# A change to a kernel

A Trainium2 kernel in raw Bass. Each change is traced through the code before it is run; then its result is given, and at the end why.

## The inputs

The reference program's inputs, by name, type and shape:

~~~text
L0_attn_inputs: float32 [1, 2048, 128]
L0_attn_Wq: float32 [128, 128]
L0_attn_bq: float32 [128]
L0_attn_Wk: float32 [128, 128]
L0_attn_bk: float32 [128]
L0_attn_Wv: float32 [128, 128]
L0_attn_bv: float32 [128]
L0_attn_Wo: float32 [128, 128]
L0_attn_bo: float32 [128]
L0_ffn_in_proj_w: float32 [384, 128]
L0_ffn_in_proj_b: float32 [384]
L0_ffn_out_proj_w: float32 [128, 128]
L0_ffn_out_proj_b: float32 [128]
L0_ffn_gate_w: float32 [8, 128]
L0_ffn_gate_b: float32 [8]
L0_ffn_expert_w: float32 [8, 128, 128]
L0_ffn_expert_b: float32 [8, 128]
L0_ffn_ln1_w: float32 [128]
L0_ffn_ln1_b: float32 [128]
L0_ffn_ln2_w: float32 [128]
L0_ffn_ln2_b: float32 [128]
L1_attn_norm_w: float32 [128]
L1_attn_in_proj_w: float32 [772, 128]
L1_attn_conv_w: float32 [512, 4]
L1_attn_conv_b: float32 [512]
L1_attn_dt_bias: float32 [4]
L1_attn_A_log: float32 [4]
L1_attn_D: float32 [4]
L1_attn_ssm_norm_w: float32 [256]
L1_attn_out_proj_w: float32 [128, 256]
L1_attn_post_norm_w: float32 [128]
L1_attn_gate_w: float32 [344, 128]
L1_attn_up_w: float32 [344, 128]
L1_attn_down_w: float32 [128, 344]
L1_ffn_gate_w: float32 [16, 128]
L1_ffn_expert_bias: float32 [16]
L1_ffn_w_gate: float32 [16, 128, 128]
L1_ffn_w_up: float32 [16, 128, 128]
L1_ffn_w_down: float32 [16, 128, 128]
L1_ffn_shared_gate_w: float32 [128, 128]
L1_ffn_shared_up_w: float32 [128, 128]
L1_ffn_shared_down_w: float32 [128, 128]
~~~

## The kernel

This version passes the check below. Parts that the changes do not touch are left out, as marked.

~~~python
from contextlib import ExitStack
import numpy as np
import concourse.bass as bass
from concourse import mybir
F32 = mybir.dt.float32
BF16 = mybir.dt.bfloat16
ALU = mybir.AluOpType
ACT = mybir.ActivationFunctionType
AX_X = mybir.AxisListType.X
P = 128
S = 2048
E = 128
NT = S // P
NB = S // 512
H = 16
D = E // H
SCALE = float(D) ** -0.5
HG = 4
NG = H // HG
NEG = -1.0e30
PAIRS = [(a, b) for a in range(3) for b in range(3)]
SCORE_ROWS = len(PAIRS) * D
OP_ROWS = 96
SHIFT_ROW = OP_ROWS - 3
NE = 8
# ... lines 26 to 62 left out
for _name, _n in (("ident", P), ("mask_qk", P), ("mask_kq", P), ("upto", P), ("after", P), ("ones", P),
# ... lines 64 to 67 left out
class Core:
    def __init__(self, nc):
        self.nc, self.sems = nc, []
    def sem(self, name):
        self.sems.append(self.nc.alloc_semaphore(name=name))
        return self.sems[-1]
# ... lines 74 to 77 left out
    def sb(self, ctx, name, shape, dt=F32):
        return ctx.enter_context(self.nc.sbuf_tensor(name, shape, dt))
# ... lines 80 to 95 left out
def load_stage(g, aps):
# ... lines 97 to 99 left out
    g.parts_dram = nc.dram_tensor("qk_parts", (2, 3, P, S), BF16, kind="Internal").ap()
    with nc.Block() as block:
        @block.sync
        def _(sp):
            sp.dma_start(g.X[:], aps["x"].rearrange("(t p) e -> p t e", p=P)).then_inc(loaded, 16)
            sp.dma_start(g.K[:], aps["consts"]).then_inc(loaded, 16)
            sp.dma_start(g.C[:], aps["cols"]).then_inc(loaded, 16)
            sp.dma_start(g.R[:], aps["rows"].partition_broadcast(P)).then_inc(loaded, 16)
            sp.dma_start(g.W[:], aps["weights"]).then_inc(loaded, 16)
            sp.wait_ge(loaded, 80)
        @block.gpsimd
        def _(pool):
            pool.memset(g.half[:], -0.5).then_inc(const_ready, 1)
# ... lines 113 to 118 left out
def project_stage(g, pre, wq, wk, wv, bq, bk, bv, rope):
    nc = g.nc
    with ExitStack() as ctx:
        XT = g.sb(ctx, pre + "XT", [P, S])
        XR = g.sb(ctx, pre + "XR", [P, NT, E]) if rope else None
        XRT = g.sb(ctx, pre + "XRT", [P, S]) if rope else XT
        SN = g.sb(ctx, pre + "SN", [P, NT, E]) if rope else None
        CS = g.sb(ctx, pre + "CS", [P, NT, E]) if rope else None
        QKF = g.sb(ctx, pre + "QKF", [P, 2, S])
        parts = g.sb(ctx, pre + "parts", [P, 2, 3, S], BF16)
# ... lines 129 to 135 left out
        v_ps, v_sb = g.sem(pre + "v_ps"), g.sem(pre + "v_sb")
        sent = g.sem(pre + "parts_sent")
        with nc.Block() as block:
            @block.sync
            def _(sp):
                if rope:
                    sp.dma_start(CS[:], g.aps["rope_cos"].rearrange("(t p) e -> p t e", p=P)).then_inc(trig, 16)
                    sp.dma_start(SN[:], g.aps["rope_sin"].rearrange("(t p) e -> p t e", p=P)).then_inc(trig, 16)
                for w in range(2):
                    for c in range(3):
                        if c < 2:
                            sp.wait_ge(high, 2 * w + c + 1)
                        else:
                            sp.wait_ge(rest, 2 * w + 2)
                        sp.dma_start(g.parts_dram[w, c], parts[:, w, c, :]).then_inc(sent, 16)
                sp.wait_ge(sent, 6 * 16)
            @block.tensor
            def _(pe):
                for t in range(NT):
                    pe.transpose(ps[:, t // 4, P * (t % 4):P * (t % 4) + P], g.X[:, t, :],
                                 g.k("ident")).then_inc(xt_ps, 1)
                if rope:
                    pe.wait_ge(roped, 3)
                    for t in range(NT):
                        pe.transpose(ps[:, 4 + t // 4, P * (t % 4):P * (t % 4) + P], XR[:, t, :],
                                     g.k("ident")).then_inc(xrt_ps, 1)
                    pe.wait_ge(xrt_sb, NB)
                pe.wait_ge(xt_sb, NB)
                for w, wt in ((0, wq), (1, wk)):
                    for b in range(NB):
                        pe.matmul(ps[:, 4 * w + b, :], g.w(wt), XRT[:, 512 * b:512 * b + 512],
                                  start=True, stop=True).then_inc(qk_ps, 1)
                pe.wait_ge(qk_sb, 1)
                for t in range(NT):
                    pe.matmul(ps[:, t // 4, P * (t % 4):P * (t % 4) + P], XT[:, P * t:P * t + P],
                              g.w(wv), start=True, stop=True).then_inc(v_ps, 1)
            @block.scalar
            def _(act):
                for b in range(NB):
                    act.wait_ge(xt_ps, 4 * b + 4)
                    nc.scalar.copy(XT[:, 512 * b:512 * b + 512], ps[:, b, :]).then_inc(xt_sb, 1)
                if rope:
                    for b in range(NB):
                        act.wait_ge(xrt_ps, 4 * b + 4)
                        nc.scalar.copy(XRT[:, 512 * b:512 * b + 512], ps[:, 4 + b, :]).then_inc(xrt_sb, 1)
                for w, bias in ((0, bq), (1, bk)):
                    act.wait_ge(qk_ps, NB * (w + 1))
                    nc.scalar.activation(QKF[:, w, :], ps[:, 4 * w:4 * w + 4, :], ACT.Identity,
                                         bias=g.c(bias)).then_inc(qk_sb, 1)
                for w in range(2):
                    act.wait_ge(qk_sb, w + 1)
                    nc.scalar.copy(parts[:, w, 0, :], QKF[:, w, :]).then_inc(high, 1)
                    act.wait_ge(rest, 2 * w + 1)
                    nc.scalar.copy(parts[:, w, 1, :], QKF[:, w, :]).then_inc(high, 1)
            @block.vector
            def _(dve):
                if rope:
                    dve.wait_ge(trig, 32)
                    pair = g.X[:].rearrange("p t (i two) -> p (t i) two", two=2)
                    sw = XR[:].rearrange("p t (i two) -> p (t i) two", two=2)
                    sn = SN[:].rearrange("p t (i two) -> p (t i) two", two=2)
                    dve.tensor_tensor(sw[:, :, 0:1], pair[:, :, 1:2], sn[:, :, 0:1], ALU.mult)
                    dve.tensor_tensor(sw[:, :, 1:2], pair[:, :, 0:1], sn[:, :, 1:2],
                                      ALU.mult).then_inc(roped, 1)
                    dve.tensor_tensor(CS[:], g.X[:], CS[:], ALU.mult).then_inc(roped, 1)
                    dve.wait_ge(roped, 2)
                    dve.tensor_tensor(XR[:], XR[:], CS[:], ALU.add).then_inc(roped, 1)
                for w in range(2):
                    dve.wait_ge(high, 2 * w + 1)
                    dve.tensor_tensor(QKF[:, w, :], QKF[:, w, :], parts[:, w, 0, :],
                                      ALU.subtract).then_inc(rest, 1)
                    dve.wait_ge(high, 2 * w + 2)
                    dve.tensor_tensor(parts[:, w, 2, :], QKF[:, w, :], parts[:, w, 1, :],
                                      ALU.subtract).then_inc(rest, 1)
                dve.wait_ge(v_ps, NT)
                dve.tensor_tensor(g.V[:], ps[:, 0:4, :].rearrange("p b (q e) -> p (b q) e", e=E),
                                  over_tiles(g.r(bv)), ALU.add).then_inc(v_sb, 1)
def attention_stage(g, pre, causal):
    nc = g.nc
    UNITS = 2 * NB
# ... lines 216 to 222 stand in the diff
        return 4 * (u % NB) + x // HG + 1 if causal else NT
# ... lines 224 to 240 stand in the diff
        QA = [g.sb(ctx, f"{pre}QA{i}", [OP_ROWS, HG, S], BF16) for i in range(2)]
        KA = [g.sb(ctx, f"{pre}KA{i}", [OP_ROWS, HG, S], BF16) for i in range(2)]
        VA = [g.sb(ctx, f"{pre}VA{i}", [P, NT, HG, 32]) for i in range(2)]
# ... lines 244 to 257 stand in the diff
        q_scores, q_read = g.sem(pre + "query_scores"), g.sem(pre + "query_scores_read")
        folded, split = g.sem(pre + "maxima_folded"), g.sem(pre + "maxima_split")
        part_step = g.sem(pre + "part_step")
        m_in = [g.sem(f"{pre}max_rows_in{i}") for i in range(2)]
        k_scores = g.sem(pre + "key_scores")
        exp_done = g.sem(pre + "exp_done")
        pv_done = g.sem(pre + "pv_done")
        ot_done = g.sem(pre + "ot_done")
        NLOAD = 2 * 3
        ROWS_UNIT = 16 * 3
        def rows_sent(it, u):
            return 16 + ROWS_UNIT * (it * (UNITS // 2) + u // 2 + 1)
        def op_loads(sp, par, group):
            by_group = g.parts_dram.rearrange("w c (n d j) t -> n w c d (j t)", n=NG, j=HG)
            parts = by_group[bass.ds(group, 1)].rearrange("o w c d x -> (o w) c d x")
            for a in range(3):
                rows = slice(3 * D * a, 3 * D * a + 3 * D)
                sp.dma_start(QA[par][rows, :, :].rearrange("r j t -> r (j t)"),
                             parts[0, a].unsqueeze(0).to_broadcast([3, D, HG * S])).then_inc(ld[par], 16)
                sp.dma_start(KA[par][rows, :, :].rearrange("r j t -> r (j t)"), parts[1]).then_inc(ld[par], 16)
        with nc.Block() as block:
# ... lines 279 to 295 stand in the diff
                    pool.tensor_copy(VA[par][:, :, :, 0:D], one).then_inc(v_ready, 1)
                copy_v(0, 0)
                copy_v(1, 1)
                with pool.Fori(0, TURNS) as it:
                    pool.wait_ge(pv_done, it * STEPS + STEPS // 2 + 2)
                    pool.sem_inc(copies_started, 1)
                    copy_v(0, 2 - 2 * it)
                    pool.wait_ge(pv_done, it * STEPS + STEPS + 2)
                    pool.sem_inc(copies_started, 1)
                    copy_v(1, 3 - 2 * it)
            @block.sync
# ... lines 307 to 317 stand in the diff
                    sp.wait_ge(split, it * UNITS + u + 1)
# ... lines 319 to 339 stand in the diff
                    par, q, j = (u // NB) % 2, x // HG, x % HG
                    qt = 4 * (u % NB) + q
                    if u % NB == 0 and x == 0 and c0 == 0:
                        pe.wait_ge(ld[par], 16 * NLOAD * (it + 1 + u // UNITS))
                    a, b = chunks(u, x)[c0]
                    if k >= 2:
                        pe.wait_ge(q_read, it * SLOTS_TURN + k - 1)
                    for c in range(a, b, 4):
                        e = min(b, c + 4)
                        diag = causal and e == qt + 1
                        mm = pe.matmul(ps1[:, k % 2, P * (c - a):P * (e - a)],
                                       QA[par][0:SHIFT_ROW, j, P * qt:P * qt + P],
                                       KA[par][0:SHIFT_ROW, j, P * c:P * e], start=True, stop=not diag)
                        if diag:
                            mm = pe.matmul(ps1[:, k % 2, P * (e - 1 - a):P * (e - a)], g.identb[:],
                                           g.mask_qk[:], start=False, stop=True)
                    mm.then_inc(q_scores, 1)
                def turn(it, k, u):
                    pe.wait_ge(q_read, it * SLOTS_TURN + k - 1)
                    pe.wait_ge(folded, it * UNITS + u + 1)
                    for q in range(4):
# ... lines 361 to 378 stand in the diff
                    if n < RING:
                        pe.wait_ge(exp_done, it * EXPS + RING)
                    else:
                        pe.wait_ge(exp_done, it * EXPS + n + 1)
                    lo = max(0, P * (s - 4 * i)) if causal else 0
                    diag = causal and s >= 4 * i
                    mm = pe.matmul(ps2[:, n % RING, lo:512], KA[par][:, j, P * s:P * s + P],
                                   QA[par][:, j, 512 * i + lo:512 * i + 512], start=True, stop=not diag)
                    if diag:
                        mm = pe.matmul(ps2[:, n % RING, lo:lo + P], g.identb[:], g.mask_kq[:],
                                       start=False, stop=True)
                    mm.then_inc(k_scores, 1)
                def sum_step(it, u, s, st):
                    par, i = (u // NB) % 2, u % NB
                    pe.wait_ge(exp_done, it * EXPS + RING + HG * (st + 1))
                    if s == 0:
                        pe.wait_ge(ot_done, it * UNITS + u + 1)
                        if i == 0:
                            pe.wait_ge(v_ready, it * 2 + par + 1)
                    lo = max(0, P * (s - 4 * i)) if causal else 0
                    for j in range(HG):
                        mm = pe.matmul(psO[32 * j:32 * j + 32, lo:512], VA[par][:, s, j, :],
                                       probs[:, st % 2, j, lo:512], start=(s == 0),
# ... lines 402 to 425 stand in the diff
                            st += 1
                    sum_step(it, *last)
            @block.scalar
            def _(act):
                def copy_out(it, u, st):
                    act.wait_ge(pv_done, it * STEPS + st + 2)
                    group = 2 * it + u // NB
                    dst = g.OT[:, bass.ds(group, 1), 512 * (u % NB):512 * (u % NB) + 512]
                    nc.scalar.copy(dst.rearrange("p o t -> p (o t)"), psO[:]).then_inc(ot_done, 1)
                act.nop().then_inc(exp_done, RING)
                act.nop().then_inc(ot_done, 1)
                with act.Fori(0, TURNS) as it:
                    st = 0
                    for u in range(UNITS):
                        for s in range(key_tiles(u)):
                            lo = max(0, P * (s - 4 * (u % NB))) if causal else 0
                            act.wait_ge(pv_done, it * STEPS + st + 1)
                            for j in range(HG):
                                n = HG * st + j
                                act.wait_ge(k_scores, it * EXPS + n + 1)
                                nc.scalar.activation(probs[:, st % 2, j, lo:512], ps2[:, n % RING, lo:512],
                                                     ACT.Exp, scale=SCALE).then_inc(exp_done, 1)
                            if s == 0 and u:
                                copy_out(it, u - 1, st)
                            st += 1
                    copy_out(it, UNITS - 1, st)
            @block.vector
            def _(dve):
                def fold(it, k, u):
                    dve.wait_ge(q_read, it * SLOTS_TURN + k)
                    if len(chunks(u, 0)) == 2:
                        ins = dve.tensor_reduce(neg_max[:, u % 2, :], part_max[:, u % 2, :, :], AX_X,
                                                ALU.max, negate=True)
                    else:
                        ins = dve.tensor_scalar(neg_max[:, u % 2, :], part_max[:, u % 2, :, 0], -1.0, None,
                                                ALU.mult)
                    ins.then_inc(folded, 1)
                def parts(it, k, u):
                    dve.wait_ge(q_scores, it * SLOTS_TURN + k + 1)
                    dve.wait_ge(m_in[u % 2], rows_sent(it, u) - ROWS_UNIT)
                    row = ps1[0:HG, k % 2, 0:512]
                    dve.tensor_copy(mrow[:, u % 2, 0, :], row).then_inc(part_step, 1)
                    dve.wait_ge(part_step, 2 * (it * UNITS + u) + 1)
                    dve.tensor_tensor(mrest[:], row, mrow[:, u % 2, 0, :], ALU.subtract).then_inc(q_read, 1)
                    dve.wait_ge(q_read, it * SLOTS_TURN + k + 1)
                    dve.tensor_copy(mrow[:, u % 2, 1, :], mrest[:]).then_inc(part_step, 1)
                    dve.wait_ge(part_step, 2 * (it * UNITS + u) + 2)
                    dve.tensor_tensor(mrow[:, u % 2, 2, :], mrest[:], mrow[:, u % 2, 1, :],
                                      ALU.subtract).then_inc(split, 1)
                    return k + 1
                def maxima_work(it, k, work):
                    for w in work:
                        if w[0] == "fold":
                            fold(it, k, w[1])
# ... lines 480 to 498 stand in the diff
        A = g.sb(ctx, pre + "A", [P, NT, E])
        AT = g.sb(ctx, pre + "AT", [P, S])
        inv = g.sb(ctx, pre + "inv", [P, NT, H])
        ps = ctx.enter_context(nc.psum_tensor(pre + "out_ps", [P, 8, 512], F32))
        o_ps, inv_done, a_done = g.sem(pre + "o_ps"), g.sem(pre + "inv_done"), g.sem(pre + "a_done")
        at_ps, at_sb = g.sem(pre + "at_ps"), g.sem(pre + "at_sb")
        y_ps, bias_in, y_done = g.sem(pre + "y_ps"), g.sem(pre + "bias_in"), g.sem(pre + "y_done")
        with nc.Block() as block:
            @block.tensor
            def _(pe):
                for t in range(NT):
                    if t >= 8:
                        pe.wait_ge(a_done, (t - 8) // 4 + 1)
                    for n in range(NG):
                        mm = pe.transpose(ps[:, t % 8, P * n:P * n + P], g.OT[:, n, P * t:P * t + P],
                                          g.k("ident"))
                    mm.then_inc(o_ps, 1)
                for t in range(NT):
                    pe.wait_ge(a_done, max(t // 4 + 1, 3 if t < 8 else 4))
                    pe.transpose(ps[:, t // 4, P * (t % 4):P * (t % 4) + P], A[:, t, :],
                                 g.k("ident")).then_inc(at_ps, 1)
                for t in range(NT):
                    pe.wait_ge(at_sb, t // 4 + 1)
                    pe.matmul(ps[:, 4 + t // 4, P * (t % 4):P * (t % 4) + P], AT[:, P * t:P * t + P],
                              g.w(wo), start=True, stop=True).then_inc(y_ps, 1)
            @block.scalar
            def _(act):
                for b in range(NB):
                    act.wait_ge(at_ps, 4 * b + 4)
                    nc.scalar.copy(AT[:, 512 * b:512 * b + 512], ps[:, b, :]).then_inc(at_sb, 1)
            @block.gpsimd
            def _(pool):
                pool.tensor_tensor(g.Y[:], g.X[:], over_tiles(g.r(bo)), ALU.add).then_inc(bias_in, 1)
            @block.vector
            def _(dve):
                for b in range(NB):
                    dve.wait_ge(o_ps, 4 * b + 4)
                    heads = ps[:, 4 * (b % 2):4 * (b % 2) + 4, :].rearrange("p q (h w) -> p (q h) w", w=32)
                    r = inv[:, 4 * b:4 * b + 4, :].rearrange("p q h -> p (q h)")
                    dve.reciprocal(r, heads[:, :, D]).then_inc(inv_done, 1)
                    dve.wait_ge(inv_done, b + 1)
                    dve.tensor_tensor(A[:, 4 * b:4 * b + 4, :].rearrange("p q (h d) -> p (q h) d", d=D),
                                      heads[:, :, 0:D], over_cols(r, D), ALU.mult).then_inc(a_done, 1)
                dve.wait_ge(y_ps, NT)
                dve.wait_ge(bias_in, 1)
                dve.tensor_tensor(g.Y[:], g.Y[:], ps[:, 4:8, :].rearrange("p b (q e) -> p (b q) e", e=E),
                                  ALU.add).then_inc(y_done, 1)
def norm_ops(g, ctx, pre, block, start, start_at, eps, weight=None, bias=None, out=None):
    nc = g.nc
    out = g.X if out is None else out
    sums = g.sb(ctx, pre + "sums", [P, NT])
    sq = g.sb(ctx, pre + "sq", [P, NT, E])
    var = g.sb(ctx, pre + "var", [P, NT])
    mean_done, centred, squared = g.sem(pre + "mean_done"), g.sem(pre + "centred"), g.sem(pre + "squared")
    var_done, rstd_done, normed = g.sem(pre + "var_done"), g.sem(pre + "rstd_done"), g.sem(pre + "normed")
    halves = [(0, NT // 2), (NT // 2, NT)]
    with g.nc.Block() as block:
        @block.vector
        def _(dve):
            for a, b in halves:
                dve.tensor_reduce(sums[:, a:b], g.Y[:, a:b, :], AX_X, ALU.add).then_inc(mean_done, 1)
            for n, (a, b) in enumerate(halves):
                dve.wait_ge(mean_done, n + 1)
                dve.scalar_tensor_tensor(out=g.Y[:, a:b, :], in0=over_cols(sums[:, a:b], E), scalar=-1.0 / E,
                                         in1=g.Y[:, a:b, :], op0=ALU.mult, op1=ALU.add).then_inc(centred, 1)
            for n, (a, b) in enumerate(halves):
                dve.wait_ge(squared, n + 1)
                dve.tensor_reduce(var[:, a:b], sq[:, a:b, :], AX_X, ALU.add).then_inc(var_done, 1)
                dve.wait_ge(var_done, 3 * n + 1)
                dve.tensor_scalar(var[:, a:b], var[:, a:b], 1.0 / E, eps, ALU.mult, ALU.add).then_inc(var_done, 1)
                dve.wait_ge(rstd_done, n + 1)
                dve.tensor_tensor(out[:, a:b, :], g.Y[:, a:b, :], over_cols(var[:, a:b], E),
                                  ALU.mult).then_inc(var_done, 1)
            if weight:
                dve.wait_ge(var_done, 6)
                dve.tensor_tensor(out[:], out[:], over_tiles(g.r(weight)), ALU.mult).then_inc(normed, 1)
                dve.wait_ge(normed, 1)
                dve.tensor_tensor(out[:], out[:], over_tiles(g.r(bias)), ALU.add).then_inc(normed, 1)
        @block.scalar
        def _(act):
            for n, (a, b) in enumerate(halves):
# ... lines 580 to 582 left out
        def _(pool):
            for n, (a, b) in enumerate(halves):
                pool.wait_ge(var_done, 3 * n + 2)
                pool.tensor_tensor(var[:, a:b], var[:, a:b], g.half[:, a:b], ALU.pow).then_inc(rstd_done, 1)
def norm_stage(g, pre, eps=1e-5, weight=None, bias=None, out=None):
    with ExitStack() as ctx:
        norm_ops(g, ctx, pre, None, None, None, eps, weight, bias, out)
def transpose_ops(g, src, ps, done, wait=None):
# ... lines 591 to 593 left out
def experts2_stage(g):
    nc = g.nc
    with ExitStack() as ctx:
        X1T = g.sb(ctx, "e2_X1T", [P, S])
# ... lines 598 to 602 left out
        first = g.sb(ctx, "e2_first", [P, NT])
        comb = g.sb(ctx, "e2_comb", [P, NT, NE])
        combT = g.sb(ctx, "e2_combT", [NE, S])
# ... lines 606 to 613 left out
        with nc.Block() as block:
            @block.sync
            def _(sp):
                sp.dma_start(eb[:], g.aps["expert_b"]).then_inc(eb_in, 16)
            @block.tensor
            def _(pe):
# ... lines 620 to 634 left out
                for t in range(NT):
# ... lines 636 to 641 left out
                    for half in range(2):
                        pe.matmul(ps[:, 2 * (t % 4) + half, :], X1T[:, P * t:P * t + P],
                                  g.w("fe")[:, 512 * half:512 * half + 512],
# ... lines 645 to 656 left out
            def _(dve):
# ... lines 658 to 665 left out
                then(dve.tensor_reduce(best[:], gates[:], AX_X, ALU.max))
                then(dve.tensor_tensor(gates[:], gates[:], over_cols(best[:], NE), ALU.subtract))
                dve.wait_ge(exps, 1)
                then(dve.tensor_reduce(first[:], gates[:], AX_X, ALU.add))
                then(dve.reciprocal(best[:], first[:]))
                then(dve.tensor_tensor(gates[:], gates[:], over_cols(best[:], NE), ALU.mult))
                left_now = gates
                for i in range(2):
                    then(dve.tensor_reduce(best[:], left_now[:], AX_X, ALU.max))
                    then(dve.tensor_tensor(mark[:], left_now[:], over_cols(best[:], NE), ALU.is_equal))
                    then(dve.tensor_tensor(mark[:], mark[:], over_tiles(g.k("rank")), ALU.mult))
                    then(dve.tensor_reduce(first[:], mark[:], AX_X, ALU.max))
                    if i == 0:
                        then(dve.tensor_tensor(pick[:, 0], mark[:], over_cols(first[:], NE), ALU.is_equal))
# ... lines 680 to 682 left out
                then(dve.tensor_tensor(pick[:, 1], mark[:], over_cols(first[:], NE), ALU.is_equal))
# ... lines 684 to 707 left out
def rms_transposed(g, ctx, pre, block_engines, src, width, weights, dstT, ps, eps=1e-6):
# ... lines 709 to 721 left out
    def dve(eng):
        eng.wait_ge(squared, 1)
        eng.tensor_reduce(ss[:], sq[:], AX_X, ALU.add).then_inc(summed, 1)
# ... lines 725 to 730 left out
    def pool(eng):
        eng.wait_ge(summed, 2)
        eng.tensor_tensor(ss[:], ss[:], g.half[:], ALU.pow).then_inc(rstd, 1)
# ... lines 734 to 740 left out
def ssm_in_stage(g, m):
    nc = g.nc
    with ExitStack() as ctx:
        UT = g.sb(ctx, "si_UT", [P, 1, S])
        pad = g.sb(ctx, "si_pad", [P, 2, CONV - 1 + S])
# ... lines 746 to 752 left out
        with nc.Block() as block:
# ... lines 754 to 788 left out
            def _(act):
# ... lines 790 to 794 left out
                for n in range(4):
# ... lines 796 to 798 left out
                    nc.scalar.copy(pad[:, n % 2, CONV - 1:CONV - 1 + S], ps[:, 4 * (n % 2):4 * (n % 2) + 4, :])\
# ... lines 800 to 806 left out
                for k in range(12):
# ... lines 808 to 810 left out
                    dst = m.xtok[:, 4 * b:4 * b + 4, P * n:P * n + P] if n < 2 else m.btok[:, 4 * b:4 * b + 4, :]
                    nc.scalar.copy(dst, src).then_inc(x_sb, 1)
            @block.vector
            def _(dve):
                rdve(dve)
                for n in range(4):
                    dve.wait_ge(moved, n + 1)
                    dve.tensor_scalar(m.xbc[:, n, :], pad[:, n % 2, CONV - 1:CONV - 1 + S],
                                      g.c("mconv", CONV * n + CONV - 1), g.c("mconvb", n),
                                      ALU.mult, ALU.add).then_inc(conv, 1)
                    for k in range(CONV - 1):
                        dve.wait_ge(conv, 4 * n + k + 1)
                        dve.scalar_tensor_tensor(out=m.xbc[:, n, :], in0=pad[:, n % 2, k:k + S],
# ... lines 824 to 830 left out
def ssm_stage(g, m):
    nc = g.nc
    C = NT
    with ExitStack() as ctx:
# ... lines 835 to 856 left out
        with nc.Block() as block:
# ... lines 858 to 867 left out
            def _(pe):
                pe.wait_ge(step, 10)
                for n, name in enumerate(("upto", "after", "ones")):
# ... lines 871 to 873 left out
                def first(c):
# ... lines 875 to 898 left out
                first(0)
                for c in range(C):
                    if c + 1 < C:
                        first(c + 1)
# ... lines 903 to 993 left out
def ssm_out_stage(g, m):
    nc = g.nc
    with ExitStack() as ctx:
        YT = g.sb(ctx, "so_YT", [P, 2, S])
# ... lines 998 to 1022 left out
def mlp_stage(g):
    nc = g.nc
    rows = [min(P, INTER - P * n) for n in range(3)]
    with ExitStack() as ctx:
        NTt = g.sb(ctx, "ml_NT", [P, 1, S])
        hid = g.sb(ctx, "ml_hid", [P, 3, S])
# ... lines 1029 to 1033 left out
        with nc.Block() as block:
            @block.sync
            def _(sp):
                sp.dma_start(g.XW[:], g.aps["experts"]).then_inc(g.experts_in, 16)
                sp.dma_start(g.sel[:], g.aps["select"]).then_inc(g.experts_in, 16)
# ... lines 1039 to 1042 left out
            def _(act):
                ract(act)
                for i, (n, b) in enumerate(steps):
# ... lines 1046 to 1050 left out
            def _(pe):
                rpe(pe)
                pe.wait_ge(t_sb, NB)
                for i, (n, b) in enumerate(steps):
# ... lines 1055 to 1069 left out
            def _(dve):
# ... lines 1071 to 1073 left out
                for i, (n, b) in enumerate(steps):
# ... lines 1075 to 1083 left out
def experts8_stage(g):
# ... lines 1085 to 1087 left out
    with ExitStack() as ctx:
        XT = g.sb(ctx, "e8_XT", [P, S])
        YT = g.sb(ctx, "e8_YT", [P, S])
# ... lines 1091 to 1094 left out
        total = g.sb(ctx, "e8_total", [P, NT])
        rest = g.sb(ctx, "e8_rest", [RE, S])
        cparts = g.sb(ctx, "e8_cparts", [96, S], BF16)
# ... lines 1098 to 1108 left out
        with nc.Block() as block:
# ... lines 1110 to 1172 left out
            def _(dve):
# ... lines 1174 to 1190 left out
                then(dve.tensor_reduce(total[:], score[:], AX_X, ALU.add))
                then(dve.reciprocal(total[:], total[:]))
                then(dve.tensor_scalar(total[:], total[:], ROUTE_SCALE, None, ALU.mult))
                then(dve.tensor_tensor(score[:], score[:], over_cols(total[:], RE), ALU.mult))
# ... lines 1195 to 1226 left out
def layers(nc, aps, out):
    with ExitStack() as ctx:
        g = Core(nc)
        g.aps = aps
# ... lines 1231 to 1239 left out
        g.half = g.sb(ctx, "minus_half", [P, NT])
        load_stage(g, aps)
        def attention(pre, causal, *names):
            with ExitStack() as actx:
                g.V = g.sb(actx, pre + "V", [P, NT, E])
                project_stage(g, pre, *names[:6], rope=causal)
                if STOP == pre + "proj":
                    return
                g.OT = g.sb(actx, pre + "OT", [P, NG, S])
                attention_stage(g, pre, causal)
# ... lines 1250 to 1252 left out
                if not causal:
# ... lines 1254 to 1264 left out
                def _(sp):
                    sp.dma_start(out.rearrange("o (t p) e -> p (o t) e", p=P), (src or g.X)[:]).then_inc(out_sent, 16)
                    sp.wait_ge(out_sent, 16)
        attention("a_", False, "wq", "wk", "wv", "bq", "bk", "bv", "wo", "bo")
        if STOP and STOP.startswith("a_"):
            return finish()
        attention("f_", True, "fq", "fk", "fv", "fbq", "fbk", "fbv", "fo", "fbo")
        if STOP and STOP.startswith("f_"):
            return finish()
        g.recycle()
        with ExitStack() as mctx:
            m = Mamba()
            m.dt = g.sb(mctx, "m_dt", [P, NT, MH])
            m.xbc = g.sb(mctx, "m_xbc", [P, 4, S])
            m.z = g.sb(mctx, "m_z", [P, NT, DI])
            m.xtok = g.sb(mctx, "m_xtok", [P, NT, DI])
            m.btok = g.sb(mctx, "m_btok", [P, NT, NS])
            ssm_in_stage(g, m)
            m.xs = g.sb(mctx, "m_xs", [P, NT, DI])
            ssm_stage(g, m)
            ssm_out_stage(g, m)
            if STOP == "m_":
                return finish(g.Y)
        with ExitStack() as xctx:
            g.XW = g.sb(xctx, "experts_w", [P, X_N])
            g.sel = g.sb(xctx, "select", [96, RE * P])
            g.experts_in = g.sem("experts_in")
            mlp_stage(g)
            norm_stage(g, "m_n")
            if STOP == "n_":
                return finish()
            experts8_stage(g)
            norm_stage(g, "x_n")
        return finish()
def host_layout(inputs):
    f = {k: np.asarray(v) for k, v in inputs.items()}
    a, m, r = "L0_attn_", "L1_attn_", "L1_ffn_"
    fw = f["L0_ffn_in_proj_w"]
    mw = f[m + "in_proj_w"]
    order = np.arange(E).reshape(NG, HG, D).transpose(0, 2, 1).reshape(E)
    down = np.zeros((3 * P, E), np.float32)
    down[:INTER] = f[m + "down_w"].T
    parts = {
        "wq": f[a + "Wq"][:, order], "wk": f[a + "Wk"][:, order], "wv": f[a + "Wv"], "wo": f[a + "Wo"],
        "fq": fw[0:E][order].T, "fk": fw[E:2 * E][order].T, "fv": fw[2 * E:].T, "fo": f["L0_ffn_out_proj_w"].T,
        "fg": f["L0_ffn_gate_w"].T, "fe": f["L0_ffn_expert_w"].transpose(2, 0, 1).reshape(E, NE * E),
        "mxbc": mw[DI:2 * DI + 2 * NS].T, "mzdt": np.concatenate([mw[0:DI], mw[2 * DI + 2 * NS:]]).T,
        "mo": f[m + "out_proj_w"].T.reshape(2, P, E).transpose(1, 0, 2).reshape(P, 2 * E),
        "mg": f[m + "gate_w"].T, "mu": f[m + "up_w"].T,
        "md": down.reshape(3, P, E).transpose(1, 0, 2).reshape(P, 3 * E), "rg": f[r + "gate_w"].T,
    }
    weights = np.ascontiguousarray(np.concatenate([parts[n] for n in W_COLS], axis=1))
    fb = f["L0_ffn_in_proj_b"]
    cols = {
        "bq": f[a + "bq"][order, None], "bk": f[a + "bk"][order, None], "fbq": fb[0:E][order, None],
        "fbk": fb[E:2 * E][order, None], "mnorm": f[m + "norm_w"][:, None],
        "mconv": f[m + "conv_w"].reshape(4, P, CONV).transpose(1, 0, 2).reshape(P, 4 * CONV),
        "mconvb": f[m + "conv_b"].reshape(4, P).T, "mssm": f[m + "ssm_norm_w"].reshape(2, P).T,
        "mpost": f[m + "post_norm_w"][:, None],
    }
    rows = {
        "bv": f[a + "bv"], "bo": f[a + "bo"], "fbv": fb[2 * E:], "fbo": f["L0_ffn_out_proj_b"],
        "ln1w": f["L0_ffn_ln1_w"], "ln1b": f["L0_ffn_ln1_b"], "ln2w": f["L0_ffn_ln2_w"],
        "ln2b": f["L0_ffn_ln2_b"], "fgb": f["L0_ffn_gate_b"], "dtb": f[m + "dt_bias"],
        "alog": f[m + "A_log"], "dskip": f[m + "D"], "ebias": f[r + "expert_bias"],
    }
    stack = lambda e, s, order: np.concatenate([f[r + e], f[r + s][None]]).transpose(order).reshape(P, -1)
    experts = {
        "gate": stack("w_gate", "shared_gate_w", (2, 0, 1)), "up": stack("w_up", "shared_up_w", (2, 0, 1)),
        "down": stack("w_down", "shared_down_w", (2, 0, 1)),
    }
    i = np.arange(P)
    consts = {
        "ident": np.eye(P), "mask_qk": np.where(i[None, :] > i[:, None], NEG, 0.0),
        "mask_kq": np.where(i[:, None] > i[None, :], NEG, 0.0),
        "upto": i[:, None] <= i[None, :], "after": i[:, None] > i[None, :], "ones": np.ones((P, P)),
        "rank": np.tile(np.arange(NE, 0, -1), (P, 1)),
    }
    inv = (1.0 / 10000.0 ** (np.arange(0, D, 2, dtype=np.float32) / D)).astype(np.float32)
    angle = (np.arange(S, dtype=np.float32)[:, None] * inv[None, :]).astype(np.float32).astype(np.float64)
# ... lines 1345 to 1350 stand in the diff
        "weights": weights, "cols": np.concatenate([cols[n] for n in C_COLS], axis=1),
        "rows": np.concatenate([rows[n] for n in R_COLS]),
        "experts": np.ascontiguousarray(np.concatenate([experts[n] for n in X_COLS], axis=1)),
# ... lines 1354 to 1359 stand in the diff
    import concourse.bacc as bacc
    from concourse.bass_utils import run_bass_kernel_spmd
    nc = bacc.Bacc("TRN2", target_bir_lowering=False, num_devices=1)
    arrays = {f"in_{n}": a for n, a in host_layout(inputs).items()}
    aps = {n[3:]: nc.dram_tensor(n, a.shape, mybir.dt.from_np(a.dtype), kind="ExternalInput").ap()
           for n, a in arrays.items()}
    out = nc.dram_tensor("out", (1, S, E), F32, kind="ExternalOutput").ap()
    layers(nc, aps, out)
    result = run_bass_kernel_spmd(nc, [arrays], core_ids=[0])
    return result.results[0]["out"]
~~~

## The check

Each version is built for the chip and then run in the instruction-level simulator with its race detector on. The run must end, and the outputs must be finite and agree with the reference within bounds. A version can fail by a data race, a semaphore race, a deadlock, NaN or inf, wrong values, a read of memory that it has not written, or a refusal by the build. The simulator fills memory that was never written with NaN and refuses most reads of bytes that still belong to an earlier tile.

## Change 1, to the kernel above

~~~diff
--- before.py
+++ after.py
@@ -216,7 +216,6 @@
     TURNS = NG // 2
     RING = 3
     PRING = 2 * HG
-    AHEAD = 16 if causal else 6
     def key_tiles(u):
         return 4 * (u % NB) + 4 if causal else NT
     def item_tiles(u, x):
@@ -224,17 +223,43 @@
     def chunks(u, x):
         n = item_tiles(u, x)
         return [(a, min(n, a + 8)) for a in range(0, n, 8)]
-    def maxima(first, last):
-        out = [("item", first, x) for x in range(AHEAD if first else 0, 16)] + [("fold", first)]
-        out += [("item", last, x) for x in range(2)] + [("turn", first)]
-        return out + [("item", last, x) for x in range(2, AHEAD)]
-    def slots(work):
-        return sum(len(chunks(w[1], w[2])) if w[0] == "item" else w[0] == "turn" for w in work)
-    before = maxima(0, 1)
-    during = [maxima(u + 1, u + 2) for u in range(UNITS)]
-    SLOTS_BEFORE = slots(before)
-    SLOTS_TURN = sum(slots(w) for w in during)
+    def stream(units):
+        out = []
+        for u in range(units):
+            items = [("item", u, x, c) for x in range(16) for c in range(len(chunks(u, x)))]
+            out += items[:2] + ([("turn", u - 1)] if u else []) + items[2:] + [("fold", u)]
+        return out
+    def cost(w):
+        if w[0] == "item":
+            a, b = chunks(w[1], w[2])[w[3]]
+            return P * (b - a) + 128
+        return 1500 if w[0] == "turn" else 200
+    def uses(work):
+        return sum(w[0] != "fold" for w in work)
     STEPS = sum(key_tiles(u) for u in range(UNITS))
+    FIRST = [sum(key_tiles(v) for v in range(u)) for u in range(UNITS + 1)]
+    SLACK = 2 if causal else 1.5
+    period = len(stream(UNITS + 1)) - len(stream(1))
+    everything = stream(UNITS + 4)
+    def schedule(n_before):
+        work = everything[n_before:n_before + period]
+        total, sofar, halves = sum(cost(w) for w in work), 0, [[] for _ in range(2 * STEPS)]
+        for w in work:
+            at = min(2 * STEPS - 1, 2 * STEPS * sofar // total)
+            sofar += cost(w)
+            halves[at].append(w)
+            if w[0] == "turn" and w[1] <= UNITS and at / 2 > FIRST[w[1]] - SLACK:
+                return None
+        return halves
+    turn0 = everything.index(("turn", 0)) + 1
+    n_before = next(n for n in range(turn0, len(everything)) if schedule(n))
+    before, halves = everything[:n_before], schedule(n_before)
+    loop_work = [w for half in halves for w in half]
+    sent_before = [w[1] for w in before if w[0] == "turn"]
+    sent_early = [w[1] for n, half in enumerate(halves) for w in half if w[0] == "turn" and n < STEPS - 2]
+    sent_late = [w[1] for n, half in enumerate(halves) for w in half if w[0] == "turn" and n >= STEPS - 2]
+    N_SENT = len(sent_before) + TURNS * (len(sent_early) + len(sent_late))
+    SLOTS_BEFORE, SLOTS_TURN = uses(before), uses(loop_work)
     EXPS = HG * STEPS
     assert SLOTS_TURN % 2 == 0 and STEPS % 2 == 0
     with ExitStack() as ctx:
@@ -244,14 +269,13 @@
         probs = g.sb(ctx, pre + "probs", [P, 2, HG, 512])
         part_max = g.sb(ctx, pre + "part_max", [P, 2, 16, 2])
         neg_max = g.sb(ctx, pre + "neg_max", [P, 2, 16])
-        ones = g.sb(ctx, pre + "ones", [3, S], BF16)
         mrest = g.sb(ctx, pre + "mrest", [HG, 512])
         mrow = g.sb(ctx, pre + "mrow", [HG, 2, 3, 512], BF16)
         ps1 = ctx.enter_context(nc.psum_tensor(pre + "ps1", [P, 2, 1024], F32))
         ps2 = ctx.enter_context(nc.psum_tensor(pre + "ps2", [P, RING, 512], F32))
         psO = ctx.enter_context(nc.psum_tensor(pre + "psO", [P, 512], F32))
         cleared = g.sem(pre + "pads_cleared")
-        ones_in = g.sem(pre + "ones_in")
+        pads_in = g.sem(pre + "pads_in")
         ld = [g.sem(f"{pre}operands_in{i}") for i in range(2)]
         v_ready = g.sem(pre + "v_copied")
         loads_started, copies_started = g.sem(pre + "loads_started"), g.sem(pre + "copies_started")
@@ -279,17 +303,11 @@
             @block.gpsimd
             def _(pool):
                 for i in range(2):
-                    pool.memset(QA[i][64:OP_ROWS, :, :], 0.0).then_inc(cleared, 1)
-                    pool.memset(KA[i][64:OP_ROWS, :, :], 0.0).then_inc(cleared, 1)
-                pool.wait_ge(cleared, 4)
-                pool.memset(ones[:], 1.0).then_inc(cleared, 1)
-                pool.wait_ge(cleared, 5)
-                for i in range(2):
                     pool.memset(VA[i][:], 0.0).then_inc(cleared, 1)
-                pool.wait_ge(cleared, 7)
+                pool.wait_ge(cleared, 2)
                 for i in range(2):
                     pool.memset(VA[i][:, :, :, D:D + 1], 1.0).then_inc(cleared, 1)
-                pool.wait_ge(cleared, 9)
+                pool.wait_ge(cleared, 4)
                 def copy_v(par, group):
                     src = g.V[:].rearrange("p t (n w) -> p n t w", n=NG)
                     one = src[:, bass.ds(group, 1)].rearrange("p o t (j d) -> p (o t) j d", j=HG)
@@ -307,11 +325,14 @@
             def _(sp):
                 for i in range(2):
                     sp.nop().then_inc(m_in[i], 16)
-                sp.wait_ge(cleared, 5)
-                for i in range(2):
-                    for j in range(HG):
-                        sp.dma_start(KA[i][SHIFT_ROW:OP_ROWS, j, :], ones[:]).then_inc(ones_in, 16)
+                def pads(i):
+                    for dst, w in ((QA, 0), (KA, 1)):
+                        sp.dma_start(dst[i][SCORE_ROWS:OP_ROWS, :, :].rearrange("r j t -> r (j t)"),
+                                     g.aps["pads"][w].bitcast(BF16)).then_inc(pads_in, 16)
+                pads(0)
                 op_loads(sp, 0, 0)
+                sp.wait_ge(ld[0], 16 * NLOAD)
+                pads(1)
                 op_loads(sp, 1, 1)
                 def send_rows(it, u):
                     par, i = (u // NB) % 2, u % NB
@@ -319,21 +340,22 @@
                     for c in range(3):
                         dst = QA[par][SHIFT_ROW + c:SHIFT_ROW + c + 1, :, 512 * i:512 * i + 512]
                         sp.dma_start(dst, mrow[:, u % 2, c, :]).then_inc(m_in[u % 2], 16)
-                send_rows(0, 0)
+                for u in sent_before:
+                    send_rows(0, u)
                 with sp.Fori(0, TURNS) as it:
-                    for u in range(UNITS):
-                        if u == NB:
-                            sp.wait_ge(pv_done, it * STEPS + STEPS // 2 + 2)
-                            sp.sem_inc(loads_started, 1)
-                            op_loads(sp, 0, 2 - 2 * it)
-                        send_rows(it, u + 1)
+                    for u in sent_early:
+                        send_rows(it, u)
+                    sp.wait_ge(pv_done, it * STEPS + STEPS // 2 + 2)
+                    sp.sem_inc(loads_started, 1)
+                    op_loads(sp, 0, 2 - 2 * it)
+                    for u in sent_late:
+                        send_rows(it, u)
                     sp.wait_ge(pv_done, it * STEPS + STEPS + 2)
                     sp.sem_inc(loads_started, 1)
                     op_loads(sp, 1, 3 - 2 * it)
                 for i in range(2):
                     sp.wait_ge(ld[i], 16 * NLOAD * (TURNS + 1))
-                    sp.wait_ge(m_in[i], rows_sent(TURNS, 0) - ROWS_UNIT * i)
-                sp.wait_ge(ones_in, 16 * 2 * HG)
+                    sp.wait_ge(m_in[i], 16 + ROWS_UNIT * ((N_SENT + 1 - i) // 2))
             @block.tensor
             def _(pe):
                 def item(it, k, u, x, c0):
@@ -361,18 +383,11 @@
                         mm = pe.transpose(ps1[0:HG, k % 2, P * q:P * q + P],
                                           neg_max[:, u % 2, HG * q:HG * q + HG], g.k("ident"))
                     mm.then_inc(q_scores, 1)
-                def uses(work):
-                    out = []
-                    for w in work:
-                        if w[0] == "item":
-                            out += [(item, w[1], w[2], c) for c in range(len(chunks(w[1], w[2])))]
-                        elif w[0] == "turn":
-                            out.append((turn, w[1]))
-                    return out
-                def maxima_work(it, k, some):
-                    for use, *what in some:
-                        use(it, k, *what)
-                        k += 1
+                def maxima_work(it, k, work):
+                    for kind, *what in work:
+                        if kind != "fold":
+                            (item if kind == "item" else turn)(it, k, *what)
+                            k += 1
                     return k
                 def key_scores(it, u, s, j, n):
                     par, i = (u // NB) % 2, u % NB
@@ -402,24 +417,23 @@
                                        stop=(s == key_tiles(u) - 1))
                     mm.then_inc(pv_done, 1)
                 pe.nop().then_inc(pv_done, 2)
-                pe.wait_ge(cleared, 9)
-                pe.wait_ge(ones_in, 16 * 2 * HG)
-                maxima_work(0, 0, uses(before))
+                pe.wait_ge(cleared, 4)
+                pe.wait_ge(pads_in, 32)
+                maxima_work(0, 0, before)
+                pe.wait_ge(pads_in, 64)
                 with pe.Fori(0, TURNS) as it:
                     st, k = 0, SLOTS_BEFORE
                     last = None
                     for u in range(UNITS):
-                        n, work = key_tiles(u), uses(during[u])
-                        share = lambda i: work[len(work) * i // (2 * n):len(work) * (i + 1) // (2 * n)]
-                        for s in range(n):
+                        for s in range(key_tiles(u)):
                             if s == 0:
                                 pe.wait_ge(m_in[u % 2], rows_sent(it, u))
                             key_scores(it, u, s, 0, HG * st)
                             key_scores(it, u, s, 1, HG * st + 1)
-                            k = maxima_work(it, k, share(2 * s))
+                            k = maxima_work(it, k, halves[2 * st])
                             key_scores(it, u, s, 2, HG * st + 2)
                             key_scores(it, u, s, 3, HG * st + 3)
-                            k = maxima_work(it, k, share(2 * s + 1))
+                            k = maxima_work(it, k, halves[2 * st + 1])
                             if last:
                                 sum_step(it, *last)
                             last = (u, s, st)
@@ -480,19 +494,16 @@
                         elif w[0] == "turn":
                             k = parts(it, k, w[1])
                         else:
-                            u, x = w[1], w[2]
-                            for c, (a, b) in enumerate(chunks(u, x)):
-                                dve.wait_ge(q_scores, it * SLOTS_TURN + k + 1)
-                                dve.tensor_reduce(part_max[:, u % 2, x, c:c + 1],
-                                                  ps1[:, k % 2, 0:P * (b - a)], AX_X, ALU.max)\
-                                   .then_inc(q_read, 1)
-                                k += 1
+                            u, x, c = w[1:]
+                            a, b = chunks(u, x)[c]
+                            dve.wait_ge(q_scores, it * SLOTS_TURN + k + 1)
+                            dve.tensor_reduce(part_max[:, u % 2, x, c:c + 1], ps1[:, k % 2, 0:P * (b - a)],
+                                              AX_X, ALU.max).then_inc(q_read, 1)
+                            k += 1
                     return k
                 maxima_work(0, 0, before)
                 with dve.Fori(0, TURNS) as it:
-                    k = SLOTS_BEFORE
-                    for u in range(UNITS):
-                        k = maxima_work(it, k, during[u])
+                    maxima_work(it, SLOTS_BEFORE, loop_work)
 def attention_out_stage(g, pre, wo, bo):
     nc = g.nc
     with ExitStack() as ctx:
@@ -1345,6 +1356,8 @@
     cos = np.repeat(np.tile(np.cos(angle), (1, H)), 2, axis=1)
     sin = np.repeat(np.tile(np.sin(angle), (1, H)), 2, axis=1)
     sin[:, 0::2] *= -1.0
+    pads = np.zeros((2, OP_ROWS - SCORE_ROWS, HG * S), np.uint16)
+    pads[1, -3:] = 0x3F80
     c32 = lambda x: np.ascontiguousarray(x, dtype=np.float32)
     return {
         "x": np.ascontiguousarray(f[a + "inputs"].reshape(S, E)),
@@ -1354,6 +1367,7 @@
         "expert_b": f["L0_ffn_expert_b"],
         "consts": c32(np.concatenate([consts[n] for n in K_COLS], axis=1)),
         "rope_cos": c32(cos), "rope_sin": c32(sin),
+        "pads": pads,
         "select": np.repeat(np.tile(np.eye(32, RE), (3, 1)), P, axis=1).astype(np.float32),
     }
 def kernel(**inputs):
~~~

### Trace

1. The diff, in order.
- Planning: `AHEAD`, `maxima` and `slots` go. `stream`, `cost`, `schedule`, `halves`, `sent_*` and `N_SENT` come in; `before`, `SLOTS_BEFORE` and `SLOTS_TURN` are redefined.
- Allocation: `ones` goes; semaphore `ones_in` becomes `pads_in`.
- Pool: memsets of `QA`, `KA` and `ones` go; `cleared` counts to 4 instead of 9.
- SP: `pads(0)`, six loads, `wait_ge(ld[0], 96)`, `pads(1)`, six loads. The sends are split into before, early and late. The final waits use `N_SENT`, with none on `pads_in`.
- PE: waits `pads_in` 32 before the first work and 64 before the loop; halves are indexed by `st`.
- DVE: one chunk per item, driven by `loop_work`.
- Host: a new array `pads`.

2. Shapes and contents of the pads. SCORE_ROWS = 9*8 = 72, so the slice 72:96 has 24 rows of 4*2048 = 8192 bf16. `pads[w]` is 24 x 8192 uint16, bitcast to bf16. `pads[1, -3:] = 0x3F80` is bf16 1.0 in rows 93..95 of `KA`, and all else is zero. Items read rows 0:93: 0..71 from `op_loads`, 72..92 from the pads. Key scores read all 96. Every row has a writer. The DMA dtype is the same on both sides after the bitcast, and no transpose or cast is asked of SP.

3. Non-causal schedule. A unit holds 32 items at 1152, plus turn 1500 and fold 200 = 38564. The period is 280 entries costing 308512 over 256 halves. Starting at n=36, turn 1 has 37064 ahead of it: half 30, and 15 > 14.5 rejects it. At n=37 it is 35912: half 29, accepted. Turns 1..8 sit at 29, 61, 93, 125, 157, 189, 221, 253. The split is at STEPS-2 = 126, so 1..4 are early and 5..8 late. N_SENT = 17; the final waits count 9 even and 8 odd sends. The even turns are 0 plus four per trip over two trips = 9, the odd ones 8. These agree.

4. Causal schedule. Unit costs with turn and fold are 8868, 17060, 27300, 35492 (unit 0 lacks a turn: 7368). Total is 177440 over 160 halves, 1109 each. Turn starts are 8904, 25836, 53648, 87732, 97624, and so on. The tightest is turn 3, at most half 44, giving a cut above about 37827, inside unit 2. So `sent_before` is [0, 1] and the loop holds turns 2..9. They fall near halves 14, 44, 53, 69, 94, 124, 133, 149; the split is 78: 2..5 early, 6..9 late. N_SENT = 18, nine each parity, which matches 1 + 4*2 for both.

5. Can a late send deadlock? SP waits `pv_done` for STEPS//2+2, reached by the sum of step STEPS/2-1, issued after half STEPS+1 (129 or 81). Unit 4 needs turn 4: half 125 or 53, both early. Turn 5 non-causal (half 157) or turn 6 causal (half 94) lies past that point. Items of unit 8 wait for the new `ld[0]` near half 219 or 124, after SP's condition. `parts(u)` waits only for the rows of u-2, sent much earlier. No cycle appears.

6. Are slots and counters consistent? Uses per trip are 280-8 = 272 and 208-8 = 200, both even, so `k % 2` survives a trip. PE and DVE walk the same list, and `halves` joined equals `loop_work`. The next trip starts at the same place plus eight units. `everything` holds 12 units, and the causal window ends in unit 10.

7. Buffer reuse with a turn two units ahead. Could rows of u+2 satisfy PE's `m_in[u % 2]` wait for u? `parts(u+2)` first does `dve.wait_ge(m_in[u % 2], rows_sent(it, u) - ROWS_UNIT)`, before `split`, so the later sends start only after the earlier count is complete. `part_max` and `neg_max` of parity u are rewritten only by items of u+2, which PE issues after `turn` u waited on `folded`. Turn 9 writes `QA[0]` columns 512..1023 after units 0..3 are finished. All closed.

8. `cleared`: two memsets reach 2, two more reach 4; PE and the V copies wait 4. The removed `QA`/`KA` memsets are replaced by the pads; `ones` has no reader left.

9. What does `pe.wait_ge(pads_in, 32)` establish? `pads(0)` issues two DMAs for 32 in all, on `pads_in`. `pads(1)` adds two more on the same semaphore. Between them stands only `sp.wait_ge(ld[0], 16 * NLOAD)`, on another semaphore, raised by the six loads. SP never waits on `pads_in`, and nothing makes PE pass its wait before `pads(1)` is issued.

10. Does `ld[0] >= 96` imply that `pads(0)` landed? The Trainium skill on DMA says that completion is not FIFO per issuing engine: each SDMA engine posts its own +1, strongly ordered only behind that engine's writes. It gives k as the largest number up to 16 dividing both slowest dims. The pads have 24 against 24, so k = 12. A load of `parts[0, a]` broadcast has slowest source dim 3 against 24, so k = 3. `KA` loads source `parts[1]`, also with 3 outermost, k = 3. Thus `ld[0]` can fill from engines 0..2 while engines 3..11 still owe increments and data for `pads(0)`.

11. Consequence. `pads(1)` then starts; with k = 12, the sequencer writes 4 of each 16 at once. Suppose `pads(0)` stands at 28 with four engines outstanding; the first DMA of `pads(1)` adds 4 and gives 32. PE passes and reads rows 72..92 of `QA[0]`/`KA[0]` that are not all written. The skill's DMA page describes precisely this for two DMAs in flight on one semaphore. The wait for 32 can be met by different increments.

12. Does any other line cover it? `pe.wait_ge(pads_in, 64)` is the full total and is sound, but it follows `maxima_work(0, 0, before)`. The removed form waited for all of `ones_in`, and `loaded`, `sent` and `trig` are waited on at their totals; `ld` and `m_in` gate later increments behind a full count. Only `pads_in` at 32 lacks such a gate.

13. Weighing. Schedule, counts, slot reuse and deadlock checks close. The ambiguous wait at 32 comes first in each attention stage. The order is missing whatever the timing, so a detector on semaphores should name it; the unordered read of the pad rows is its consequence. The doubt is whether the detector treats one issuing queue as completing in order, in which case `ld[0]` would cover `pads(0)` and the kernel would pass. The forecast is a semaphore race on `pads_in`.

Verdict before the run: it fails with a semaphore race (chance of passing: 32 in 100).

### Result

The version failed with a semaphore race.

~~~text
SemaphoreRace: SP (I-255) increments semaphore 116:a_pads_in from 32 to 48 and is not ordered after PE (I-397)'s wait for it >= 32, which can be met by SP (I-246) (incremented it to 16), SP (I-247) (incremented it to 32) and also by SP (I-247) (incremented it to 32) and this update: on hardware the wait may pass after either.
~~~

## Trying a fix

Steps 9 to 11 found it. I-246 and I-247 are the two DMAs of `pads(0)` that bring `a_pads_in` to 16 and 32. I-255 is the first DMA of `pads(1)`, raising it to 48. I-397 is `pe.wait_ge(pads_in, 32)`. SP must hold `pads(1)` until the first 32 is complete.

~~~diff
--- before.py
+++ after.py
@@ -333,4 +333,5 @@
                 op_loads(sp, 0, 0)
                 sp.wait_ge(ld[0], 16 * NLOAD)
+                sp.wait_ge(pads_in, 32)
                 pads(1)
                 op_loads(sp, 1, 1)
~~~

SP's new wait can be met only by both DMAs of `pads(0)`, so every increment of `pads(1)` comes after those that PE counts at 32. The wait for 64 is the total. `pads(0)` depends on nothing later, so no deadlock arises, and the `f_` stage shares the code. `send_rows` overwrites pad rows only after PE's waits. The remaining risk is a fault that the early stop hid, in the two-ahead turns or the values; the counts recounted for them close. Chance of passing: 88 in 100.

The patched version passed the check.

The run confirms that SP's wait for 32 removes the race and that the check finds no further fault behind it; it was not run on a chip. The patch cures the fault. It gives up the overlap of `pads(1)` and the second `op_loads` with pads still landing. "SP must hold `pads(1)`" is too strong: a separate semaphore for each `pads(i)`, with PE waiting for 32 on each, would also do. No other printed place needs mending.

## Why change 1 failed

Rule: for a wait for at least a count, an increment that the wait did not count is safe when it is ordered after the wait, or after the increments that the wait counted. `pads(1)` had neither order. The Trainium skill's DMA page gives the reason: engines finish independently, so early increments of a later DMA can fill a count meant for an earlier one on the same semaphore. A wait for the total of all DMAs in flight on it is sound, which is why the two DMAs of `pads(0)` may share one.

Before the change PE waited for `ones_in` only at its total, 16 * 2 * HG = 128, so no increment lay beyond the count. By the page a chip could read unlanded pad rows; that is not run.

The trace in hindsight. The forecast was right, for the right cause; steps 9 to 11 decided it. Two counts are false, though neither bears on the verdict: step 3 gives the non-causal period as 280 entries, but a unit has 32 items, a turn and a fold, so it is 8 * 34 = 272; step 6 takes 280 - 8 = 272 uses from it, but the uses are 272 - 8 = 264, which is still even. Some smaller points are off too, again without bearing on the verdict. The causal halves in steps 4 and 5 are estimates: the cut falls at 38856, which puts turns 2 to 9 at halves 13, 44, 52, 68, 93, 124, 132 and 148, on the same sides of 78, and the first item of unit 8 at half 123. In step 7, `neg_max` is rewritten by the fold of u+2, not by its items; that fold comes later still, so the conclusion holds. Recounted: 12 and 3 engines; 38564 and 308512 without the mask, 177440 over 160 halves with it; 264 and 200 uses; 17 and 18 sends.

The doubt in step 13, whether order on one issuing queue would count as completion order, is settled: the checker does not let the `ld[0]` wait stand for `pads(0)`. The pass of the patched version agrees with steps 3 to 8 on schedule, slots and deadlock, as far as the simulator shows.

To carry over. When one total wait on a DMA semaphore is split into a partial wait and a later total, check that every increment beyond the partial count is ordered after that wait or after the increments that it counts; a wait on another semaphore fed by the same queue does not show that the earlier DMAs landed when the DMAs it counts run on fewer SDMA engines, as here (3 against 12).
